# A change to a kernel

A Trainium2 kernel in Tile. Each change is traced through the code before it is run; then its result is given, and at the end why.

## The inputs

From the reference program:

~~~python
kernel_name = 'mk_recurrent_d1_jaxref_r4_34a3f0'
~~~

The reference program's inputs, by name, type and shape:

~~~text
L0_attn_x: float32 [4, 2048, 256]
L0_attn_Wq: float32 [256, 256]
L0_attn_bq: float32 [256]
L0_attn_Wk: float32 [256, 256]
L0_attn_bk: float32 [256]
L0_attn_Wv: float32 [256, 256]
L0_attn_bv: float32 [256]
L0_attn_gamma: float32 [1]
L0_ffn_w_gate: float32 [704, 256]
L0_ffn_w_up: float32 [704, 256]
L0_ffn_w_down: float32 [256, 704]
~~~

## The kernel

This version passes the check below. Lines that stand in the diff are not repeated here, as marked.

~~~python
from contextlib import ExitStack
import concourse.bass as bass
import concourse.tile as tile
from concourse import mybir
from concourse.masks import make_identity
from concourse._compat import with_exitstack
F32 = mybir.dt.float32
BF16 = mybir.dt.bfloat16
F16 = mybir.dt.float16
AF = mybir.ActivationFunctionType
ALU = mybir.AluOpType
AX = mybir.AxisListType
LN_EPS = 1e-5
ATT_EPS = 1e-6
MIN_SCALE = 1e-12
BLK = 16
F16_EXPONENT = 0x7C00
DOWN = 1.0 - 2.0**-24
@with_exitstack
def kernel_body(
    ctx: ExitStack,
    tc: tile.TileContext,
    x: bass.AP,
    wq: bass.AP,
    bq: bass.AP,
    wk: bass.AP,
    bk: bass.AP,
    wv: bass.AP,
    bv: bass.AP,
    gamma: bass.AP,
    w_gate: bass.AP,
    w_up: bass.AP,
    w_down: bass.AP,
    out: bass.AP,
):
    nc = tc.nc
    B, C, L = x.shape
    FF = w_gate.shape[0]
    P = 128
# ... lines 40 to 86 stand in the diff
    nc.gpsimd.memset(ones, 1.0)
    ones16 = const.tile([P, P], BF16, tag="ones16", name="ones16")
    nc.gpsimd.memset(ones16, 1.0)
    rows16 = []
    for i in range(2):
# ... lines 92 to 360 stand in the diff
            for k in range(KC):
# ... lines 362 to 367 stand in the diff
            nc.vector.scalar_tensor_tensor(
                G1[:, c, :], r_b, bqk_col[:, i : i + 1], ps[:, c, :], ALU.mult, ALU.add
            )
# ... lines 371 to 388 stand in the diff
            row = slice(32 * i, 32 * i + 1)
            m16 = alg.tile([P, L], BF16, tag="m16", name=f"m16_{b}_{i}", bufs=2)
            nc.vector.tensor_copy(m16, m_b)
# ... lines 392 to 454 stand in the diff
    'L0_attn_bq',
    'L0_attn_Wk',
    'L0_attn_bk',
    'L0_attn_Wv',
    'L0_attn_bv',
    'L0_attn_gamma',
    'L0_ffn_w_gate',
    'L0_ffn_w_up',
    'L0_ffn_w_down',
]
_OUTS = [((4, 2048, 256), 'float32')]
def kernel(**inputs):
    import numpy as _np
    import concourse.bacc as _bacc
    import concourse.tile as _tile
    from concourse import mybir as _mybir
    from concourse.bass_utils import run_bass_kernel_spmd as _run
    nc = _bacc.Bacc("TRN2", target_bir_lowering=False, num_devices=1)
    arrays, args = {}, []
    for name in _INS:
        a = _np.ascontiguousarray(inputs[name])
        arrays[f"in_{name}_dram"] = a
        args.append(nc.dram_tensor(f"in_{name}_dram", a.shape, _mybir.dt.from_np(a.dtype), kind="ExternalInput").ap())
    for i, (shape, dtype) in enumerate(_OUTS):
        dt = _mybir.dt.from_np(_np.dtype(dtype))
        args.append(nc.dram_tensor(f"out_{i}_dram", shape, dt, kind="ExternalOutput").ap())
    with _tile.TileContext(nc) as tc:
        kernel_body(tc, *args)
    r = _run(nc, [arrays], core_ids=[0])
    got = tuple(r.results[0][f"out_{i}_dram"] for i in range(len(_OUTS)))
    return got[0]
~~~

## The check

Each version is built for the chip and then run in the instruction-level simulator with its race detector on. The run must end, and the outputs must be finite and agree with the reference within bounds. A version can fail by a data race, a semaphore race, a deadlock, NaN or inf, wrong values, a read of memory that it has not written, or a refusal by the build. The simulator fills memory that was never written with NaN and refuses most reads of bytes that still belong to an earlier tile. Tile gives a tile its slot at its first write; tiles of one tag take their slots in the order in which the code first writes them, while other ready work may be reordered; a deadlock over slots is found when the kernel is built.

## Change 1, to the kernel above

~~~diff
--- before.py
+++ after.py
@@ -40,47 +40,65 @@
     T = 2
     GT = T * P
     NG = C // GT
+    N = B * NG
     KC = L // P
     NB = FF // 64
     NIC = (FF + P - 1) // P
+    HF = T * FF
     first_row = [min(ic * P, FF - P) for ic in range(NIC)]
+    I32 = mybir.dt.int32
+    U16 = mybir.dt.uint16
+    ctx.enter_context(tc.manual_schedule())
     const = ctx.enter_context(tc.tile_pool(name="const", bufs=1))
-    wide = ctx.enter_context(tc.tile_pool(name="wide", bufs=2))
     small = ctx.enter_context(tc.tile_pool(name="small", bufs=3))
-    roll = ctx.enter_context(tc.tile_pool(name="roll", bufs=NG + 3))
-    xin = ctx.enter_context(tc.tile_pool(name="xin", bufs=2 * NG))
+    tok = ctx.enter_context(tc.tile_pool(name="tok", bufs=1))
+    alg = ctx.enter_context(tc.tile_pool(name="alg", bufs=1))
     ps_tp = ctx.enter_context(tc.tile_pool(name="ps_tp", bufs=2, space=bass.MemoryType.PSUM))
     ps_gu = ctx.enter_context(tc.tile_pool(name="ps_gu", bufs=2, space=bass.MemoryType.PSUM))
     ps_od = ctx.enter_context(tc.tile_pool(name="ps_od", bufs=3, space=bass.MemoryType.PSUM))
     ps_gr = ctx.enter_context(tc.tile_pool(name="ps_gr", bufs=1, space=bass.MemoryType.PSUM))
-    setup_ctx = ExitStack()
-    setup = setup_ctx.enter_context(tc.tile_pool(name="setup", bufs=1))
-    def group_of(t: bass.AP, b: int, g: int) -> bass.AP:
+    def group_of(t: bass.AP, n: int) -> bass.AP:
+        b, g = divmod(n, NG)
         return t[b, g * GT : (g + 1) * GT, :].rearrange("(p t) d -> p t d", t=T)
     x_sb = {}
-    def load_x(b: int):
-        for g in range(NG):
-            xt = xin.tile([P, T, L], F32, tag="x", name=f"x_{b}_{g}")
-            nc.sync.dma_start(xt, group_of(x, b, g))
-            x_sb[b, g] = xt
+    def load_x(n: int):
+        if n < N:
+            xt = tok.tile([P, T, L], F32, tag="x", name=f"x_{n}", bufs=15)
+            nc.sync.dma_start(xt, group_of(x, n))
+            x_sb[n] = xt
+    chunks = [(j0, min(4, NB - j0)) for j0 in range(0, NB, 4)]
+    wgu_n = []
     load_x(0)
-    wgu_n = setup.tile([P, NB, L], F32, tag="wgu_n", name="wgu_n")
-    nc.scalar.dma_start(wgu_n[0:64], w_gate.rearrange("(j p) k -> p j k", p=64))
-    nc.scalar.dma_start(wgu_n[64:128], w_up.rearrange("(j p) k -> p j k", p=64))
-    wd_n = setup.tile([P, KC, FF], F32, tag="wd_n", name="wd_n")
-    nc.scalar.dma_start(wd_n, w_down.rearrange("(t p) i -> p t i", p=P))
+    for j0, nb in chunks:
+        w = tok.tile([P, HF], F32, tag="h", name=f"wgu_n{j0}", bufs=4)
+        rows = slice(j0 * 64, (j0 + nb) * 64)
+        for p0, part, queue in ((0, w_gate, nc.scalar), (64, w_up, nc.sync)):
+            queue.dma_start(
+                w[p0 : p0 + 64, 0 : nb * L].rearrange("p (j k) -> p j k", k=L),
+                part[rows, :].rearrange("(j p) k -> p j k", p=64),
+            )
+        wgu_n.append(w)
+    load_x(1)
+    load_x(2)
+    wd_n = tok.tile([P, HF], F32, tag="h", name="wd_n", bufs=4)
+    nc.sync.dma_start(
+        wd_n.rearrange("p (t i) -> p t i", t=KC), w_down.rearrange("(t p) i -> p t i", p=P)
+    )
+    load_x(3)
     wqk_n = const.tile([P, 2, KC, L], F32, tag="wqk_n", name="wqk_n")
-    nc.scalar.dma_start(wqk_n[:, 0], wq.rearrange("(t p) k -> p t k", p=P))
-    nc.scalar.dma_start(wqk_n[:, 1], wk.rearrange("(t p) k -> p t k", p=P))
+    nc.sync.dma_start(wqk_n[:, 0], wq.rearrange("(t p) k -> p t k", p=P))
+    nc.sync.dma_start(wqk_n[:, 1], wk.rearrange("(t p) k -> p t k", p=P))
+    load_x(4)
     wv_sb = const.tile([P, KC, L], F32, tag="wv", name="wv_sb")
-    nc.scalar.dma_start(wv_sb, wv.rearrange("(t p) k -> p t k", p=P))
+    nc.sync.dma_start(wv_sb, wv.rearrange("(t p) k -> p t k", p=P))
     bqk_col = const.tile([P, 2 * KC], F32, tag="bqk", name="bqk_col")
-    nc.scalar.dma_start(bqk_col[:, 0:KC], bq.rearrange("(c p) -> p c", p=P))
-    nc.scalar.dma_start(bqk_col[:, KC:], bk.rearrange("(c p) -> p c", p=P))
+    nc.sync.dma_start(bqk_col[:, 0:KC], bq.rearrange("(c p) -> p c", p=P))
+    nc.sync.dma_start(bqk_col[:, KC:], bk.rearrange("(c p) -> p c", p=P))
     bv_col = const.tile([P, KC], F32, tag="bv", name="bv_col")
-    nc.scalar.dma_start(bv_col, bv.rearrange("(c p) -> p c", p=P))
+    nc.sync.dma_start(bv_col, bv.rearrange("(c p) -> p c", p=P))
     gam = const.tile([P, 1], F32, tag="gam", name="gam")
-    nc.scalar.dma_start(gam, gamma.partition_broadcast(P))
+    nc.sync.dma_start(gam, gamma.partition_broadcast(P))
+    load_x(5)
     ident = const.tile([P, P], F32, tag="ident", name="ident")
     make_identity(nc, ident)
     ones = const.tile([P, P], F32, tag="ones", name="ones")
@@ -92,269 +110,301 @@
         r16 = const.tile([P, L], BF16, tag=f"rows{i}", name=f"rows{i}")
         nc.gpsimd.memset(r16, 0.0)
         rows16.append(r16)
-    def per_block(t: bass.AP, n: int) -> bass.AP:
-        return t.unsqueeze(2).to_broadcast([P, n, BLK])
-    def blocks(t: bass.AP) -> bass.AP:
-        return t.rearrange("p (n k) -> p n k", k=BLK)
-    def quantize(src: bass.AP, F: int, nm: str) -> bass.AP:
-        n = F // BLK
+    xns = []
+    for i in range(5):
+        xn = const.tile([P, T, L + 1], F32, tag=f"xn{i}", name=f"xn{i}")
+        nc.gpsimd.memset(xn[:, :, L : L + 1], 1.0)
+        xns.append(xn)
+    nc.scalar.activation(small.tile([P, 1], F32, tag="warm", name="warm"), ones[:, 0:1], AF.Silu)
+    def scaled(src: bass.AP, F: int, kind: str, nm: str):
+        n, a = F // BLK, src.shape[1]
+        most = {"x": T * L, "h": HF}[kind]
         groups = src.rearrange("p a (n k) -> p a n k", k=BLK)
-        sc = small.tile([P, n], F32, tag="sc", name=f"sc_{nm}")
+        sc = small.tile([P, most // BLK], F32, tag=f"sc{kind}", name=f"sc_{nm}")[:, 0:n]
         nc.vector.tensor_reduce(sc, groups, AX.X, ALU.max, apply_absolute_value=True)
         nc.vector.tensor_scalar(sc, sc, 1.0 / 6.0, MIN_SCALE, ALU.mult, ALU.max)
-        inv = small.tile([P, n], F32, tag="half", name=f"inv_{nm}")
+        inv = small.tile([P, most // BLK], F32, tag=f"inv{kind}", name=f"inv_{nm}", bufs=1)[:, 0:n]
         nc.vector.reciprocal(inv, sc)
         nc.vector.tensor_scalar(inv, inv, DOWN, None, ALU.mult)
-        y = wide.tile([P, F], F32, tag="ab", name=f"y_{nm}")
-        a = src.shape[1]
+        y = tok.tile([P, most], F32, tag=f"y{kind}", name=f"y_{nm}", bufs=2)[:, 0:F]
         nc.vector.tensor_tensor(
             y.rearrange("p (a n k) -> p a n k", a=a, k=BLK),
             groups,
             inv.rearrange("p (a n) -> p a n", a=a).unsqueeze(3).to_broadcast([P, a, n // a, BLK]),
             ALU.mult,
         )
-        t = wide.tile([P, F], F16, tag="sg", name=f"t_{nm}")
+        t = tok.tile([P, most], F16, tag=f"t{kind}", name=f"t_{nm}", bufs=2)[:, 0:F]
         upper = y.bitcast(BF16).rearrange("p (f two) -> p f two", two=2)[:, :, 1]
         nc.scalar.activation(t, upper, AF.Copy, scale=1.0 + 2.0**-9)
-        m = wide.tile([P, F], BF16, tag="f", name=f"m_{nm}")
-        U16 = mybir.dt.uint16
+        return sc, y, t, F, kind, nm
+    def rounded(state) -> bass.AP:
+        sc, y, t, F, kind, nm = state
+        n = F // BLK
+        most = {"x": T * L, "h": HF}[kind]
+        m = tok.tile([P, most], BF16, tag=f"m{kind}", name=f"m_{nm}")[:, 0:F]
         nc.vector.tensor_scalar(m.bitcast(U16), t.bitcast(U16), F16_EXPONENT, None, ALU.bitwise_and)
         nc.vector.tensor_scalar(m, m.bitcast(F16), 1.0, 96.0, ALU.max, ALU.mult)
-        q = wide.tile([P, F], BF16, tag="acc", name=f"q_{nm}")
+        q = tok.tile([P, most], BF16, tag=f"q{kind}", name=f"q_{nm}")[:, 0:F]
         nc.vector.tensor_tensor(q, m, t, ALU.add)
         nc.vector.tensor_tensor(q, q, m, ALU.subtract)
-        nc.vector.tensor_tensor(blocks(y), blocks(q), per_block(sc, n), ALU.mult)
+        nc.vector.tensor_tensor(
+            y.rearrange("p (n k) -> p n k", k=BLK),
+            q.rearrange("p (n k) -> p n k", k=BLK),
+            sc.unsqueeze(2).to_broadcast([P, n, BLK]),
+            ALU.mult,
+        )
         return y
-    def inv_sqrt(dst: bass.AP, v: bass.AP, nm: str):
+    def inv_sqrt(dst: bass.AP, v: bass.AP, eng, nm: str):
         shape = list(v.shape)
-        y = small.tile(shape, F32, tag=f"isq_y{shape[0]}", name=f"isq_y_{nm}", bufs=1)
-        r = small.tile(shape, F32, tag=f"isq_r{shape[0]}", name=f"isq_r_{nm}", bufs=1)
-        nc.scalar.activation(y, v, AF.Sqrt)
-        nc.vector.reciprocal(r, y)
-        nc.vector.tensor_tensor(r, r, v, ALU.mult)
-        nc.vector.tensor_tensor(y, y, r, ALU.add)
-        nc.vector.tensor_scalar(y, y, 0.5, None, ALU.mult)
-        nc.vector.reciprocal(dst, y)
-    stats = {}
-    def statistics(b: int):
-        mv = small.tile([P, NG * T, 2], F32, tag="mv", name=f"mv_{b}", bufs=2)
-        for g in range(NG):
-            for t in range(T):
-                st = small.tile([P, 6], F32, tag="bn", name=f"bn_{b}_{g}_{t}")
-                nc.vector.bn_stats(st, x_sb[b, g][:, t, :])
-                nc.vector.bn_aggr(mv[:, g * T + t, :], st)
-        ve = small.tile([P, NG * T], F32, tag="ve", name=f"ve_{b}", bufs=2)
+        y = small.tile(shape, F32, tag=f"isq_y{shape}", name=f"isq_y_{nm}")
+        r = small.tile(shape, F32, tag=f"isq_r{shape}", name=f"isq_r_{nm}")
+        nc.vector.tensor_scalar(y.bitcast(I32), v.bitcast(I32), 1, None, ALU.logical_shift_right)
+        nc.vector.tensor_scalar(
+            y.bitcast(I32), y.bitcast(I32), -1.0, float(0x5F3759DF), ALU.mult, ALU.add
+        )
+        for i in range(4):
+            eng.tensor_tensor(r, y, y, ALU.mult)
+            eng.tensor_tensor(r, r, v, ALU.mult)
+            eng.tensor_scalar(r, r, -0.5, 1.5, ALU.mult, ALU.add)
+            eng.tensor_tensor(y if i < 3 else dst, y, r, ALU.mult)
+    stats, xnt, xqt, hs, hq, gates = {}, {}, {}, {}, {}, {}
+    grams, whole = {}, {}
+    def statistics(n: int):
+        if n >= N:
+            return
+        mv = small.tile([P, T, 2], F32, tag="mv", name=f"mv_{n}")
+        st = small.tile([P, T, 6], F32, tag="bn", name=f"bn_{n}")
+        for t in range(T):
+            nc.vector.bn_stats(st[:, t, :], x_sb[n][:, t, :])
+        for t in range(T):
+            nc.vector.bn_aggr(mv[:, t, :], st[:, t, :])
+        ve = small.tile([P, T], F32, tag="ve", name=f"ve_{n}")
         nc.vector.tensor_scalar(ve, mv[:, :, 1], LN_EPS, None, ALU.add)
-        rstd = small.tile([P, NG * T], F32, tag="rstd", name=f"rstd_{b}", bufs=2)
-        inv_sqrt(rstd, ve, f"ln{b}")
-        stats[b] = mv, rstd
-    statistics(0)
-    wgu = const.tile([P, KC, NB * P], F32, tag="wgu", name="wgu")
-    for j0 in range(0, NB, 4):
-        nb = min(4, NB - j0)
-        wz = quantize(wgu_n[:, j0 : j0 + nb, :], nb * L, f"gu{j0}")
-        for c in range(KC):
-            tp = ps_tp.tile([P, 512], F32, tag="tp", name=f"tp_gu{j0}_{c}")
-            for j in range(nb):
-                nc.tensor.transpose(
-                    tp[:, j * P : (j + 1) * P], wz[:, j * L + c * P : j * L + (c + 1) * P], ident
-                )
-            nc.scalar.copy(wgu[:, c, j0 * P : (j0 + nb) * P], tp[:, : nb * P])
-    wdt = const.tile([P, NIC, L], F32, tag="wdt", name="wdt")
-    wdz = quantize(wd_n, KC * FF, "d")
-    for ic in range(NIC):
-        f0 = first_row[ic]
-        tp = ps_tp.tile([P, 512], F32, tag="tp", name=f"tp_d{ic}")
-        for t in range(KC):
-            nc.tensor.transpose(
-                tp[:, t * P : (t + 1) * P], wdz[:, t * FF + f0 : t * FF + f0 + P], ident
-            )
-        seen = ic * P - f0
-        if seen:
-            nc.vector.memset(wdt[0:seen, ic, :], 0.0)
-        nc.scalar.copy(wdt[seen:, ic, :], tp[seen:, :L])
-    wqkt = const.tile([P, KC, 2 * L], F32, tag="wqkt", name="wqkt")
-    for c in range(KC):
-        tp = ps_tp.tile([P, 512], F32, tag="tp", name=f"tp_qk{c}")
-        for s in range(2):
-            for t in range(KC):
-                o = s * L + t * P
-                nc.tensor.transpose(tp[:, o : o + P], wqk_n[:, s, t, c * P : (c + 1) * P], ident)
-        nc.scalar.copy(wqkt[:, c, :], tp)
-    nb_col = const.tile([P, 2 * KC], F32, tag="nb", name="nb_col")
-    nc.vector.tensor_scalar(nb_col, bqk_col, float(C), None, ALU.mult)
-    bv_b = const.tile([P, KC, P], F32, tag="bvb", name="bv_b")
-    for c in range(KC):
-        nc.scalar.activation(bv_b[:, c, :], ones, AF.Copy, scale=bv_col[:, c : c + 1])
-    setup_ctx.close()
-    alg = ctx.enter_context(tc.tile_pool(name="alg", bufs=1))
-    xns = []
-    for i in range(3):
-        xn = const.tile([P, T, L + 1], F32, tag=f"xn{i}", name=f"xn{i}")
-        nc.gpsimd.memset(xn[:, :, L : L + 1], 1.0)
-        xns.append(xn)
-    xnt, gates = {}, {}
-    def front(b: int, g: int, gram):
-        nm = f"{b}_{g}"
-        mv, rstd = stats[b]
-        xn = xns[(b * NG + g) % len(xns)]
+        rstd = small.tile([P, T], F32, tag="rstd", name=f"rstd_{n}")
+        inv_sqrt(rstd, ve, nc.gpsimd, f"ln{n}")
+        stats[n] = mv, rstd
+    def normalize(n: int):
+        if n >= N:
+            return
+        mv, rstd = stats.pop(n)
         for t in range(T):
-            i = g * T + t
             nc.vector.tensor_scalar(
-                xn[:, t, 0:L],
-                x_sb[b, g][:, t, :],
-                mv[:, i, 0:1],
-                rstd[:, i : i + 1],
+                xns[n % len(xns)][:, t, 0:L],
+                x_sb[n][:, t, :],
+                mv[:, t, 0:1],
+                rstd[:, t : t + 1],
                 ALU.subtract,
                 ALU.mult,
             )
+    def evict(dst: bass.AP, src: bass.AP):
+        nc.scalar.copy(dst, src)
+    def gram_step(n: int):
+        if n >= N:
+            return
+        b, g = divmod(n, NG)
+        if g == 0:
+            grams[b] = ps_gr.tile([P, 512], F32, tag="gram", name=f"gram_{b}")
+        xn = xns[n % len(xns)]
         for t in range(T):
             for c, o in ((0, 0), (1, L + 1)):
                 nc.tensor.matmul(
-                    gram[:, o : o + L + 1 - c * P],
+                    grams[b][:, o : o + L + 1 - c * P],
                     xn[:, t, c * P : (c + 1) * P],
                     xn[:, t, c * P : L + 1],
                     start=(g == 0 and t == 0 and c == 0),
                     stop=(g == NG - 1 and t == T - 1),
                     skip_group_check=True,
                 )
-        tp = ps_tp.tile([P, 512], F32, tag="tp", name=f"tp_xn{nm}")
+    def turn_xn(n: int):
+        if n >= N:
+            return
+        xn = xns[n % len(xns)]
+        tp = ps_tp.tile([P, 512], F32, tag="tp", name=f"tp_xn{n}")
         for c in range(KC):
             for t in range(T):
                 o = c * GT + t * P
                 nc.tensor.transpose(tp[:, o : o + P], xn[:, t, c * P : (c + 1) * P], ident)
-        xt = roll.tile([P, KC, GT], F32, tag="xnt", name=f"xnt_{nm}")
-        nc.scalar.copy(xt.rearrange("p c t -> p (c t)"), tp)
-        xnt[b, g] = xt
-        xq = quantize(xn[:, :, 0:L], T * L, f"x{nm}")
-        tp = ps_tp.tile([P, 512], F32, tag="tp", name=f"tp_xq{nm}")
+        xt = tok.tile([P, KC, GT], F32, tag="xnt", name=f"xnt_{n}", bufs=12)
+        evict(xt.rearrange("p c t -> p (c t)"), tp)
+        xnt[n] = xt
+    def scale_x(n: int):
+        return scaled(xns[n % len(xns)][:, :, 0:L], T * L, "x", f"x{n}") if n < N else None
+    x_on_grid = {}
+    def round_x(n: int, state):
+        if n < N:
+            x_on_grid[n] = rounded(state)
+    def turn_xq(n: int):
+        if n >= N:
+            return
+        xq = x_on_grid.pop(n)
+        tp = ps_tp.tile([P, 512], F32, tag="tp", name=f"tp_xq{n}")
         for c in range(KC):
             for t in range(T):
                 o = c * GT + t * P
                 s = t * L + c * P
                 nc.tensor.transpose(tp[:, o : o + P], xq[:, s : s + P], ident)
-        xqt = wide.tile([P, KC, GT], F32, tag="xqt", name=f"xqt_{nm}")
-        nc.scalar.copy(xqt.rearrange("p c t -> p (c t)"), tp)
-        h = wide.tile([P, T * FF], F32, tag="h", name=f"h_{nm}")
-        for t in range(T):
-            for j0 in range(0, NB, 4):
-                nb = min(4, NB - j0)
-                gu = ps_gu.tile([P, 512], F32, tag="gu", name=f"gu_{nm}_{t}_{j0}")
-                for c in range(KC):
-                    nc.tensor.matmul(
-                        gu[:, : nb * P],
-                        xqt[:, c, t * P : (t + 1) * P],
-                        wgu[:, c, j0 * P : (j0 + nb) * P],
-                        start=(c == 0),
-                        stop=(c == KC - 1),
-                    )
-                pair = gu[:, : nb * P].rearrange("p (j s f) -> p j s f", s=2, f=64)
-                si = wide.tile([P, 4, 64], F32, tag="si", name=f"si_{nm}_{t}_{j0}", bufs=3)
-                nc.scalar.activation(si[:, :nb, :], pair[:, :, 0, :], AF.Silu)
-                up = wide.tile([P, 4, 64], F32, tag="up", name=f"up_{nm}_{t}_{j0}", bufs=3)
-                nc.scalar.copy(up[:, :nb, :], pair[:, :, 1, :])
-                o = t * FF + j0 * 64
-                nc.gpsimd.tensor_tensor(
-                    h[:, o : o + nb * 64],
-                    si[:, :nb, :].rearrange("p j f -> p (j f)"),
-                    up[:, :nb, :].rearrange("p j f -> p (j f)"),
-                    ALU.mult,
-                )
-        return h
-    def back(b: int, g: int, h):
-        nm = f"{b}_{g}"
-        hq = quantize(h.rearrange("p (t f) -> p t f", t=T), T * FF, f"h{nm}")
-        hqt = wide.tile([P, NIC, GT], F32, tag="hqt", name=f"hqt_{nm}")
-        for i0 in range(0, NIC, 2):
-            tp = ps_tp.tile([P, 512], F32, tag="tp", name=f"tp_h{nm}_{i0}")
-            for i in range(2):
-                for t in range(T):
-                    o = i * GT + t * P
-                    s = t * FF + first_row[i0 + i]
-                    nc.tensor.transpose(tp[:, o : o + P], hq[:, s : s + P], ident)
-            nc.scalar.copy(hqt[:, i0 : i0 + 2, :].rearrange("p c t -> p (c t)"), tp)
-        od = ps_od.tile([P, T, L], F32, tag="od", name=f"dn_{nm}")
+        xt = tok.tile([P, KC, GT], F32, tag="xqt", name=f"xqt_{n}", bufs=2)
+        evict(xt.rearrange("p c t -> p (c t)"), tp)
+        xqt[n] = xt
+    def gate_up(n: int, t: int, j0: int, nb: int):
+        if n not in hs:
+            hs[n] = tok.tile([P, HF], F32, tag="h", name=f"h_{n}", bufs=4)
+        gu = ps_gu.tile([P, 512], F32, tag="gu", name=f"gu_{n}_{t}_{j0}")
+        for c in range(KC):
+            nc.tensor.matmul(
+                gu[:, : nb * P],
+                xqt[n][:, c, t * P : (t + 1) * P],
+                wgu[:, c, j0 * P : (j0 + nb) * P],
+                start=(c == 0),
+                stop=(c == KC - 1),
+            )
+        pair = gu[:, : nb * P].rearrange("p (j s f) -> p j s f", s=2, f=64)
+        si = tok.tile([P, 4, 64], F32, tag="si", name=f"si_{n}_{t}_{j0}", bufs=3)
+        nc.scalar.activation(si[:, :nb, :], pair[:, :, 0, :], AF.Silu)
+        up = tok.tile([P, 4, 64], F32, tag="up", name=f"up_{n}_{t}_{j0}", bufs=3)
+        nc.scalar.copy(up[:, :nb, :], pair[:, :, 1, :])
+        o = t * FF + j0 * 64
+        nc.gpsimd.tensor_tensor(
+            hs[n][:, o : o + nb * 64],
+            si[:, :nb, :].rearrange("p j f -> p (j f)"),
+            up[:, :nb, :].rearrange("p j f -> p (j f)"),
+            ALU.mult,
+        )
+    def scale_h(n: int):
+        return scaled(hs.pop(n).rearrange("p (t f) -> p t f", t=T), HF, "h", f"h{n}")
+    hqt = {}
+    def turn_h(n: int, i0: int):
+        if i0 == 0:
+            hqt[n] = tok.tile([P, NIC, GT], F32, tag="hqt", name=f"hqt_{n}", bufs=2)
+        tp = ps_tp.tile([P, 512], F32, tag="tp", name=f"tp_h{n}_{i0}")
+        for i in range(2):
+            for t in range(T):
+                o = i * GT + t * P
+                s = t * FF + first_row[i0 + i]
+                nc.tensor.transpose(tp[:, o : o + P], hq[n][:, s : s + P], ident)
+        evict(hqt[n][:, i0 : i0 + 2, :].rearrange("p c t -> p (c t)"), tp)
+    def down(n: int):
+        od = ps_od.tile([P, T, L], F32, tag="od", name=f"dn_{n}")
         for t in range(T):
             for ic in range(NIC):
                 nc.tensor.matmul(
                     od[:, t, :],
-                    hqt[:, ic, t * P : (t + 1) * P],
+                    hqt[n][:, ic, t * P : (t + 1) * P],
                     wdt[:, ic, :],
                     start=(ic == 0),
                     stop=(ic == NIC - 1),
                 )
-        gate = roll.tile([P, T, L], F32, tag="gate", name=f"gate_{nm}")
+        return od
+    def gate_of(n: int, od):
+        gate = tok.tile([P, T, L], F32, tag="gate", name=f"gate_{n}", bufs=8)
         nc.scalar.activation(gate, od, AF.Silu)
-        gates[b, g] = gate
-    def spread(t: bass.AP, nm: str) -> bass.AP:
-        wide_t = alg.tile([P, KC, P], F32, tag="spread", name=f"sp_{nm}", bufs=2)
-        ps = ps_od.tile([P, 512], F32, tag="od", name=f"pb_{nm}")
-        for c in range(KC):
-            nc.scalar.activation(wide_t[:, c, :], ones, AF.Copy, scale=t[:, c : c + 1])
-            nc.tensor.matmul(
-                ps[:, c * P : (c + 1) * P], wide_t[:, c, :], ident, start=True, stop=True
-            )
-        return ps[:, 0:L]
-    def attention(b: int, gram):
+        gates[n] = gate
+    def attend(n: int):
+        M, m_rows = whole[n // NG]
+        od = ps_od.tile([P, T, L], F32, tag="od", name=f"at_{n}")
+        xt = xnt.pop(n)
+        for t in range(T):
+            for c in range(KC):
+                nc.tensor.matmul(
+                    od[:, t, :],
+                    xt[:, c, t * P : (t + 1) * P],
+                    M[:, c, :],
+                    start=(c == 0),
+                    stop=False,
+                )
+            nc.tensor.matmul(od[:, t, :], ones16, m_rows, start=False, stop=True)
+        return od
+    def finish(n: int, od, adder):
+        gate = gates.pop(n)
+        nc.vector.tensor_tensor(gate, gate, od, ALU.mult)
+        adder.tensor_tensor(gate, gate, x_sb.pop(n), ALU.add)
+        nc.sync.dma_start(group_of(out, n), gate)
+    def spread_out(t: bass.AP, nm: str):
+        w = alg.tile([P, KC, P], F32, tag="spread", name=f"sp_{nm}")
+        for c in range(KC):
+            nc.scalar.activation(w[:, c, :], ones, AF.Copy, scale=t[:, c : c + 1])
+        return w
+    def spread_rows(dst: bass.AP, w: bass.AP, nm: str):
+        ps = ps_tp.tile([P, 512], F32, tag="tp", name=f"pb_{nm}")
+        for c in range(KC):
+            nc.tensor.matmul(ps[:, c * P : (c + 1) * P], w[:, c, :], ident, start=True, stop=True)
+        evict(dst, ps[:, 0:L])
+    def attention(b: int):
+        gram = grams[b]
         S = alg.tile([P, KC, L + 1], F32, tag="S", name=f"S_{b}")
-        nc.scalar.copy(S[:, 0, :], gram[:, 0 : L + 1])
-        nc.scalar.copy(S[:, 1, P : L + 1], gram[:, L + 1 : L + 2 + P])
-        ps = ps_od.tile([P, 512], F32, tag="od", name=f"pS_{b}")
+        evict(S[:, 0, :], gram[:, 0 : L + 1])
+        evict(S[:, 1, P : L + 1], gram[:, L + 1 : L + 2 + P])
+        w = spread_out(S[:, :, L], f"u{b}")
+        yield
+        ps = ps_tp.tile([P, 512], F32, tag="tp", name=f"pS_{b}")
         nc.tensor.transpose(ps[:, 0:P], S[:, 0, P:L], ident)
-        nc.scalar.copy(S[:, 1, 0:P], ps[:, 0:P])
-        ps = spread(S[:, :, L], f"u{b}")
-        u_b = alg.tile([P, L], F32, tag="ub", name=f"ub_{b}")
-        nc.scalar.copy(u_b, ps)
-        n2 = small.tile([P, 2 * KC], F32, tag="n2", name=f"n2_{b}")
-        ru = small.tile([P, 2 * KC], F32, tag="ru", name=f"ru_{b}")
+        evict(S[:, 1, 0:P], ps[:, 0:P])
+        u_b = alg.tile([P, L], F32, tag="row", name=f"ub_{b}", bufs=3)
+        spread_rows(u_b, w, f"u{b}")
+        yield
+        n2 = small.tile([P, 2 * KC], F32, tag="n2", name=f"n2_{b}", bufs=1)
+        ru = small.tile([P, 2 * KC], F32, tag="ru", name=f"ru_{b}", bufs=1)
         Q = alg.tile([P, KC, L], F32, tag="Q", name=f"Q_{b}")
-        for i in range(2 * KC):
-            s, t = divmod(i, KC)
-            ps = ps_od.tile([P, 512], F32, tag="od", name=f"px_{b}_{i}")
-            for k in range(KC):
-                nc.tensor.matmul(
-                    ps[:, 0 : L + 1],
-                    wqkt[:, k, i * P : (i + 1) * P],
-                    S[:, k, :],
-                    start=(k == 0),
-                    stop=(k == KC - 1),
-                )
-            prod = alg.tile([P, L], F32, tag="prod", name=f"prod_{b}_{i}", bufs=2)
-            nc.vector.scalar_tensor_tensor(
-                prod,
-                ps[:, 0:L],
-                1.0,
-                wqk_n[:, s, t, :],
-                ALU.mult,
-                ALU.mult,
-                accum_out=n2[:, i : i + 1],
-            )
-            nc.vector.tensor_copy(ru[:, i : i + 1], ps[:, L : L + 1])
+        for s in range(2):
+            xs = []
+            for t in range(KC):
+                i = s * KC + t
+                ps = ps_od.tile([P, 512], F32, tag="od", name=f"px_{b}_{i}")
+                for k in range(KC):
+                    nc.tensor.matmul(
+                        ps[:, 0 : L + 1],
+                        wqkt[:, k, i * P : (i + 1) * P],
+                        S[:, k, :],
+                        start=(k == 0),
+                        stop=(k == KC - 1),
+                    )
+                xs.append(ps)
+            yield
+            for t in range(KC):
+                i = s * KC + t
+                ps = xs[t]
+                prod = alg.tile([P, L], F32, tag="prod", name=f"prod_{b}_{i}")
+                nc.vector.scalar_tensor_tensor(
+                    prod,
+                    ps[:, 0:L],
+                    1.0,
+                    wqk_n[:, s, t, :],
+                    ALU.mult,
+                    ALU.mult,
+                    accum_out=n2[:, i : i + 1],
+                )
+                nc.vector.tensor_copy(ru[:, i : i + 1], ps[:, L : L + 1])
+                if s == 0:
+                    nc.vector.scalar_tensor_tensor(
+                        Q[:, t, :], u_b, bqk_col[:, i : i + 1], ps[:, 0:L], ALU.mult, ALU.add
+                    )
             if s == 0:
-                nc.vector.scalar_tensor_tensor(
-                    Q[:, t, :], u_b, bqk_col[:, i : i + 1], ps[:, 0:L], ALU.mult, ALU.add
-                )
-        r = small.tile([P, 2 * KC], F32, tag="r", name=f"r_{b}")
+                yield
+        r = small.tile([P, 2 * KC], F32, tag="r", name=f"r_{b}", bufs=1)
         nc.vector.tensor_tensor(r, ru, nb_col, ALU.add)
         nc.vector.tensor_tensor(ru, ru, r, ALU.add)
         nc.vector.tensor_tensor(ru, ru, bqk_col, ALU.mult)
         nc.vector.tensor_tensor(n2, n2, ru, ALU.add)
-        inv = small.tile([P, 2 * KC], F32, tag="invn", name=f"inv_{b}")
-        inv_sqrt(inv, n2, f"n{b}")
-        nc.vector.tensor_tensor(r, r, inv, ALU.mult)
+        inv = small.tile([P, 2 * KC], F32, tag="invn", name=f"inv_{b}", bufs=1)
+        inv_sqrt(inv, n2, nc.gpsimd, f"n{b}")
+        nc.gpsimd.tensor_tensor(r, r, inv, ALU.mult)
+        yield
+        yield
         for t in range(KC):
             nc.vector.tensor_scalar(Q[:, t, :], Q[:, t, :], inv[:, t : t + 1], None, ALU.mult)
-        ps = ps_od.tile([P, KC, L], F32, tag="od", name=f"pq_{b}")
+        w = spread_out(r[:, 0:KC], f"r{b}")
+        yield
+        ps = ps_tp.tile([P, KC, L], F32, tag="tp", name=f"pq_{b}")
         for k in range(KC):
             for t in range(KC):
                 nc.tensor.transpose(
                     ps[:, k, t * P : (t + 1) * P], Q[:, t, k * P : (k + 1) * P], ident
                 )
         R = alg.tile([P, KC, L], F32, tag="R", name=f"R_{b}")
-        nc.scalar.copy(R, ps)
-        ps = spread(r[:, 0:KC], f"r{b}")
-        r_b = alg.tile([P, L], F32, tag="rb", name=f"rb_{b}")
-        nc.scalar.copy(r_b, ps)
+        evict(R, ps)
+        r_b = alg.tile([P, L], F32, tag="row", name=f"rb_{b}", bufs=3)
+        spread_rows(r_b, w, f"r{b}")
+        yield
         ps = ps_od.tile([P, KC, L], F32, tag="od", name=f"pa_{b}")
         for c in range(KC):
             j = slice(L + c * P, L + (c + 1) * P)
@@ -362,6 +412,7 @@
                 nc.tensor.matmul(
                     ps[:, c, :], wqkt[:, k, j], R[:, k, :], start=(k == 0), stop=(k == KC - 1)
                 )
+        yield
         G1 = alg.tile([P, KC, L], F32, tag="G1", name=f"G1_{b}")
         for c in range(KC):
             i = KC + c
@@ -371,18 +422,37 @@
             nc.vector.tensor_scalar(
                 G1[:, c, :], G1[:, c, :], inv[:, i : i + 1], 1.0, ALU.mult, ALU.add
             )
+        yield
         ps = ps_od.tile([P, 2, L], F32, tag="od", name=f"pg_{b}")
-        for k in range(KC):
-            nc.tensor.matmul(ps[:, 0, :], ones, G1[:, k, :], start=(k == 0), stop=(k == KC - 1))
-        for k in range(KC):
-            nc.tensor.matmul(
-                ps[:, 1, :], bv_b[:, k, :], G1[:, k, :], start=(k == 0), stop=(k == KC - 1)
-            )
-        tg = alg.tile([P, L], F32, tag="tg", name=f"tg_{b}")
+        for i in range(2):
+            for k in range(KC):
+                nc.tensor.matmul(
+                    ps[:, i, :],
+                    bv_b[:, k, :] if i else ones,
+                    G1[:, k, :],
+                    start=(k == 0),
+                    stop=(k == KC - 1),
+                )
+        pm = ps_od.tile([P, KC, L], F32, tag="od", name=f"pm_{b}")
+        for c in range(KC):
+            for k in range(KC):
+                nc.tensor.matmul(
+                    pm[:, c, :],
+                    wv_sb[:, k, c * P : (c + 1) * P],
+                    G1[:, k, :],
+                    start=(k == 0),
+                    stop=(k == KC - 1),
+                )
+        tg = alg.tile([P, L], F32, tag="row", name=f"tg_{b}", bufs=3)
         nc.vector.scalar_tensor_tensor(tg, r_b, ATT_EPS, ps[:, 0, :], ALU.mult, ALU.add)
         nc.vector.reciprocal(tg, tg)
         nc.vector.tensor_scalar(tg, tg, gam, None, ALU.mult)
-        m_b = alg.tile([P, L], F32, tag="mb", name=f"mb_{b}")
+        M = alg.tile([P, KC, L], F32, tag="M", name=f"M_{b}", bufs=2)
+        nc.vector.tensor_tensor(M, pm, tg.unsqueeze(1).to_broadcast([P, KC, L]), ALU.mult)
+        for c in range(KC):
+            d = M[:, c, c * P : (c + 1) * P]
+            nc.gpsimd.tensor_tensor(d, d, ident, ALU.add)
+        m_b = alg.tile([P, L], F32, tag="row", name=f"mb_{b}", bufs=3)
         nc.vector.tensor_tensor(m_b, tg, ps[:, 1, :], ALU.mult)
         r16 = rows16[b % 2]
         for i in range(3):
@@ -392,63 +462,149 @@
             nc.gpsimd.tensor_copy(r16[row, :], m16[row, :])
             if i < 2:
                 nc.vector.tensor_tensor(m_b, m_b, m16, ALU.subtract)
-        ps = ps_od.tile([P, KC, L], F32, tag="od", name=f"pm_{b}")
-        for c in range(KC):
-            for k in range(KC):
-                nc.tensor.matmul(
-                    ps[:, c, :],
-                    wv_sb[:, k, c * P : (c + 1) * P],
-                    G1[:, k, :],
-                    start=(k == 0),
-                    stop=(k == KC - 1),
-                )
-        M = alg.tile([P, KC, L], F32, tag="M", name=f"M_{b}", bufs=2)
-        nc.vector.tensor_tensor(
-            M, ps, tg.unsqueeze(1).to_broadcast([P, KC, L]), ALU.mult
-        )
-        for c in range(KC):
-            d = M[:, c, c * P : (c + 1) * P]
-            nc.vector.tensor_tensor(d, d, ident, ALU.add)
-        return M, r16
-    def finish(b: int, g: int, M, m_rows):
-        od = ps_od.tile([P, T, L], F32, tag="od", name=f"at_{b}_{g}")
-        xt, gate = xnt.pop((b, g)), gates.pop((b, g))
-        for t in range(T):
-            for c in range(KC):
-                nc.tensor.matmul(
-                    od[:, t, :],
-                    xt[:, c, t * P : (t + 1) * P],
-                    M[:, c, :],
-                    start=(c == 0),
-                    stop=False,
-                )
-            nc.tensor.matmul(od[:, t, :], ones16, m_rows, start=False, stop=True)
-        nc.vector.tensor_tensor(gate, gate, od, ALU.mult)
-        nc.gpsimd.tensor_tensor(gate, gate, x_sb.pop((b, g)), ALU.add)
-        nc.sync.dma_start(group_of(out, b, g), gate)
-    order = [(b, g) for b in range(B) for g in range(NG)]
-    grams, whole = {}, {}
-    def start(b: int, g: int):
-        if g == 0:
-            grams[b] = ps_gr.tile([P, 512], F32, tag="gram", name=f"gram_{b}")
-        h = front(b, g, grams[b])
-        if g == NG - 1:
-            whole[b] = attention(b, grams[b])
-        return h
-    h = start(0, 0)
-    for i, (b, g) in enumerate(order):
-        ahead = start(*order[i + 1]) if i + 1 < len(order) else None
-        back(b, g, h)
-        h = ahead
-        if b > 0 and 1 <= g <= NG // 2:
-            finish(b - 1, 2 * g - 2, *whole[b - 1])
-            finish(b - 1, 2 * g - 1, *whole[b - 1])
-        if b + 1 < B and g == NG // 2:
-            load_x(b + 1)
-        if b + 1 < B and g == NG // 2 + 1:
-            statistics(b + 1)
-    for g in range(NG):
-        finish(B - 1, g, *whole[B - 1])
+        whole[b] = M, r16
+    wgu = const.tile([P, KC, NB * P], F32, tag="wgu", name="wgu")
+    def scale_gu(i: int):
+        nb = chunks[i][1]
+        return scaled(wgu_n[i][:, 0 : nb * L].unsqueeze(1), nb * L, "h", f"gu{i}")
+    def turn_gu(i: int, wz):
+        j0, nb = chunks[i]
+        for c in range(KC):
+            tp = ps_tp.tile([P, 512], F32, tag="tp", name=f"tp_gu{j0}_{c}")
+            for j in range(nb):
+                nc.tensor.transpose(
+                    tp[:, j * P : (j + 1) * P], wz[:, j * L + c * P : j * L + (c + 1) * P], ident
+                )
+            evict(wgu[:, c, j0 * P : (j0 + nb) * P], tp[:, : nb * P])
+    wdt = const.tile([P, NIC, L], F32, tag="wdt", name="wdt")
+    def turn_d(wdz):
+        for ic in range(NIC):
+            f0 = first_row[ic]
+            tp = ps_tp.tile([P, 512], F32, tag="tp", name=f"tp_d{ic}")
+            for t in range(KC):
+                nc.tensor.transpose(
+                    tp[:, t * P : (t + 1) * P], wdz[:, t * FF + f0 : t * FF + f0 + P], ident
+                )
+            seen = ic * P - f0
+            if seen:
+                nc.gpsimd.memset(wdt[0:seen, ic, :], 0.0)
+            evict(wdt[seen:, ic, :], tp[seen:, :L])
+    wqkt = const.tile([P, KC, 2 * L], F32, tag="wqkt", name="wqkt")
+    def turn_qk():
+        for c in range(KC):
+            tp = ps_tp.tile([P, 512], F32, tag="tp", name=f"tp_qk{c}")
+            for s in range(2):
+                for t in range(KC):
+                    o = s * L + t * P
+                    nc.tensor.transpose(
+                        tp[:, o : o + P], wqk_n[:, s, t, c * P : (c + 1) * P], ident
+                    )
+            evict(wqkt[:, c, :], tp)
+    nb_col = const.tile([P, 2 * KC], F32, tag="nb", name="nb_col")
+    bv_b = const.tile([P, KC, P], F32, tag="bvb", name="bv_b")
+    def spread_biases():
+        nc.gpsimd.tensor_scalar(nb_col, bqk_col, float(C), None, ALU.mult)
+        for c in range(KC):
+            nc.scalar.activation(bv_b[:, c, :], ones, AF.Copy, scale=bv_col[:, c : c + 1])
+    statistics(0)
+    w0 = scale_gu(0)
+    normalize(0)
+    gram_step(0)
+    turn_xn(0)
+    s0 = scale_x(0)
+    turn_gu(0, rounded(w0))
+    round_x(0, s0)
+    turn_xq(0)
+    for t in range(T):
+        gate_up(0, t, *chunks[0])
+    w1 = scale_gu(1)
+    statistics(1)
+    turn_gu(1, rounded(w1))
+    for t in range(T):
+        gate_up(0, t, *chunks[1])
+    normalize(1)
+    w2 = scale_gu(2)
+    gram_step(1)
+    turn_xn(1)
+    s1 = scale_x(1)
+    turn_gu(2, rounded(w2))
+    for t in range(T):
+        gate_up(0, t, *chunks[2])
+    round_x(1, s1)
+    turn_xq(1)
+    statistics(2)
+    normalize(2)
+    gram_step(2)
+    turn_xn(2)
+    s2 = scale_x(2)
+    statistics(3)
+    round_x(2, s2)
+    normalize(3)
+    statistics(4)
+    turn_qk()
+    for t in range(T):
+        for chunk in chunks:
+            gate_up(1, t, *chunk)
+    turn_xq(2)
+    wd = scaled(wd_n.unsqueeze(1), HF, "h", "d")
+    h_state = scale_h(0)
+    wdz = rounded(wd)
+    hq[0] = rounded(h_state)
+    gram_step(3)
+    turn_xn(3)
+    s3 = scale_x(3)
+    h_state = scale_h(1)
+    round_x(3, s3)
+    hq[1] = rounded(h_state)
+    normalize(4)
+    statistics(5)
+    spread_biases()
+    load_x(6)
+    load_x(7)
+    load_x(8)
+    att = None
+    for s in range(2, N + 2):
+        load_x(s + 7)
+        if s < N:
+            for t in range(T):
+                for chunk in chunks:
+                    gate_up(s, t, *chunk)
+        if s == 2:
+            turn_d(wdz)
+        n = s - 2
+        turn_h(n, 0)
+        turn_h(n, 2)
+        gram_step(s + 2)
+        turn_h(n, 4)
+        hq.pop(n)
+        turn_xn(s + 2)
+        if s + 2 < N and (s + 2) % NG == NG - 1:
+            att = attention((s + 2) // NG)
+        if att:
+            next(att, None)
+        if s < N:
+            h_state = scale_h(s)
+        od = down(n)
+        if att:
+            next(att, None)
+        s_x = scale_x(s + 2)
+        gate_of(n, od)
+        turn_xq(s + 1)
+        f = s - 8
+        od = attend(f) if f >= 0 else None
+        if att:
+            next(att, None)
+        if s < N:
+            hq[s] = rounded(h_state)
+        if od is not None:
+            finish(f, od, nc.gpsimd)
+        if att:
+            next(att, None)
+        round_x(s + 2, s_x)
+        normalize(s + 3)
+        statistics(s + 4)
+    for f in range(N - 6, N):
+        finish(f, attend(f), nc.vector)
 _INS = [
     'L0_attn_x',
     'L0_attn_Wq',
~~~

### Trace

1. Hunks in order.
- Setup: adds `N`, `HF`, `tc.manual_schedule()`; replaces pools `wide`, `roll`, `xin`, `setup` with `tok` and an earlier `alg`. Weight loads share tag "h" (4 slots); "x" has 15 slots.
- Quantizer: split into `scaled` and `rounded`, tags y/t/m/q per kind, y and t with 2 slots.
- `inv_sqrt`: shift seed plus four Newton steps on GpSimd.
- Front and back: split into `statistics`, `normalize`, `gram_step`, `turn_xn`, `turn_xq`, `gate_up`, `turn_h`, `down`, `attend`, `finish`.
- `attention`: becomes a generator; its PSUM tiles move between "tp" and "od"; row tiles share tag "row" (3).
- Tail: `M` and `pm` move up; weight helpers; a hand-written prologue and a loop `for s in range(2, N + 2)`.

2. Numbers. B=4, C=2048, L=256 give GT=256, NG=8, N=32, KC=2. The calls `turn_h(n, 0)`, `2`, `4` and `*chunks[2]` imply NIC=6 and three chunks. FF is `w_gate.shape[0]`, 704 in the input list (NB=11, HF=1408), and makes the `seen` case meaningful. A chunk of 4*256=1024 columns fits HF, and `wd_n` is KC*FF = HF exactly.

3. Does SBUF hold it, at FF=704? const: 4096+2048+28+512+512+256+1024+10280+11264+6144+4096+16+1024 = 41300. tok: x 30720, h 22528, yx 4096, yh 11264, tx 2048, th 5632, m and q 7680, xnt 24576, xqt 4096, si/up 6144, hqt 12288, gate 16384 = 147456. alg: 2056+1024+3072+2048+1024+2048+2048+4096+1024 = 18440. small is about 3000 with padding. The total is near 210400 against about 208 KiB, as the Trainium skill's SBUF page gives the usable size. It fits narrowly. PSUM is 2+2+3+1 = 8 banks, which fits.

4. Are the weight bytes in "h" replaced too early? Order of first writes: wgu_n0, wgu_n4, wgu_n8, wd_n, h_0, h_1, … `h_0` needs wgu_n0, whose readers sit in `scale_gu(0)`, earlier. h_1, h_2 and h_3 follow chunks 1 and 2 and `wd_n`, all read in the prologue by `scaled`. In the loop h_4 needs h_0, popped by `scale_h(0)`. This tag closes.

5. Does attention finish in time? Its yields are: after `w`, after `u_b`, after px(s=0), after the s==0 consumers, after px(s=1), two bare, after the second `w`, after `r_b`, after pa, after G1: eleven. Each step has four `next` calls. `attention(0)` starts at s=5 (s+2=7); calls 1-4, 5-8, 9-12 fall in s=5, 6, 7. The twelfth, at the end of s=7, sets `whole[0]`, and `attend(0)` runs at s=8. The last batch starts at s=29, ends at 31, and `attend(24)` is at s=32. This closes.

6. Gram bank: one slot. gram_1 starts in `gram_step(8)` at s=6; both evictions of gram_0 run in the first `next` at s=5. Its `start` is set only for g=0, t=0, c=0, which suits the bank-wide bit clear the Trainium skill's PSUM page describes; the columns 0..256 and 257..385 are disjoint. "od": at s=13 `at_5` plus two px make three; at s=14 px2, px3 and dn make three, consumed at the next calls. That closes.

7. Are xn buffers overwritten early? `normalize(s + 3)` at step s replaces xn of s-2; `scale_x`, `gram_step`, `turn_xn` of s+2 precede it and use another index. xn of s-2 was last read at s-4. The ones column was memset and is never rewritten.

8. "x": `load_x(s + 7)` at s=8 needs the slot of x_0, read last by `finish(0)` later in step 8. The sync queue waits there; the GpSimd add of `finish(0)` needs nothing issued later on sync, since its gate comes from ACT and VectorE. A stall, then release; no cycle. "gate" with 8 slots: gate at s-2 needs gate s-10, stored in step s-2.

9. `inv_sqrt`: the shift is on int32 bits, the mult/add in fp32 rounds the seed by tens of units, and four Newton steps absorb that. Operands are SBUF, so GpSimd is legal; PSUM reads in `finish` and `M` stay on VectorE.

10. "yh", two slots. Now y_h1, from the prologue line `h_state = scale_h(1)`: which slot is free? `wdz = rounded(wd)` returns y_d, read only by `turn_d(wdz)` under `if s == 2:`. `hq[0]` is y_h0, read by `turn_h(0, …)`, after `turn_d`. Neither reader precedes y_h1 in the code.

11. Can those readers still run while VectorE waits to write y_h1? PE order after that point: `gate_up(2, …)` six times (T=2 by three chunks), then `turn_d`. `gu` has two banks, so the third `gu` tile needs the first drained by ACT's Silu and copy. ACT order under `manual_schedule`: the `nc.scalar.activation(t, upper, …)` of `scale_h(1)` comes first, then `spread_biases`, then the Silu and copy of `gate_up(2)`. That activation reads y_h1.

12. The ring is then: VectorE's y_h1 write waits for `turn_d`'s transposes; these queue on PE behind the third `gu` matmul; that waits for ACT's drain; ACT stands at the activation that reads y_h1. The Trainium skill's PSUM page gives strict FIFO for ACT and VectorE, and its TensorE page keeps matmuls in program order, so issue in code order cannot get past this. Could reordering escape? If the engines were allowed to reorder, `turn_d` might run and free the slot; but `tc.manual_schedule()` reads as keeping the written order. How that call treats ready work is not printed, which leaves some doubt.

13. Steady state of the same tag: `scale_h(s)` at step s comes after `turn_h(s - 2, …)`, so two slots suffice; only the prologue holds y_d, y_h0 and y_h1 together. "yx" has y_{s+2} written after `turn_xq(s)` of step s-1, so it holds. "xqt" and "hqt" close likewise.

14. Weighing: space, PSUM, xn reuse and the attention timing hold. The single fault met is the third live "yh" tile in a two-slot tag before its first reader, closing a ring over VectorE, ACT and PE at the first loop step. The forecast is a slot deadlock, expected when the kernel is built, unless the written order is not binding.

Verdict before the run: it deadlocks (chance of passing: 20 in 100).

### Result

The version deadlocked.

~~~text
DeadlockException: Deadlock detected!
Tile x_15_1881 (needed by I-1882, InstDMACopy from kernel.py::67) is waiting for a slot of tag 'x' of pool 'tok' (bufs=15); all of that tag's slots are held by x_0_81, x_10_912, x_11_1080, x_12_1248, x_13_1447, x_14_1660, x_1_92, x_2_94, x_3_98, x_4_103, x_5_114, x_6_713, x_7_715, x_8_717, x_9_719.
Tile gu_2_0_8_738 (needed by I-739, InstMatmult from kernel.py::254) is waiting for a slot of tag 'gu' of pool 'ps_gu' (bufs=2); all of that tag's slots are held by gu_2_0_0_722, gu_2_0_4_730.
Tile y_h1_661 (needed by I-662, InstTensorTensor from kernel.py::130) is waiting for a slot of tag 'yh' of pool 'tok' (bufs=2); all of that tag's slots are held by y_d_606, y_h0_616.
If the tiles on a line above must be live at the same time, raise bufs= for their tag or give some of them another tag.
  line 637, in kernel: with _tile.TileContext(nc) as tc:
~~~

## Trying a fix

Steps 10 to 12 found it: y_h1_661 waits for tag yh, whose two slots y_d_606 and y_h0_616 hold, while gu_2_0_8_738 stands before `turn_d(wdz)` on PE. The repair here places y_d's reader before `scale_h(1)`; a third slot would strain step 3's space.

~~~diff
--- before.py
+++ after.py
@@ -551,4 +551,5 @@
     wdz = rounded(wd)
     hq[0] = rounded(h_state)
+    turn_d(wdz)
     gram_step(3)
     turn_xn(3)
@@ -570,6 +571,4 @@
                 for chunk in chunks:
                     gate_up(s, t, *chunk)
-        if s == 2:
-            turn_d(wdz)
         n = s - 2
         turn_h(n, 0)
~~~

With `turn_d(wdz)` ahead of `scale_h(1)`, y_h1 takes y_d's slot, and y_h2 takes that of y_h0 after `turn_h(0, …)`. The transposes need only `rounded(wd)` and the two tp banks, each drained by ACT at once. No bytes are added. x_15 waits for `finish(0)`, which needs nothing later on the sync queue, so it should clear. What remains is a hidden fault, such as the narrow SBUF total or wrong values. Chance of passing: 77 in 100.

The patched version passed the check.

The pass confirms that the written order of `turn_d(wdz)` was the fault, and that the `x_15` and `gu` waits clear with it; the patched version was not run on a chip. The patch cures the fault and keeps two "yh" slots. It gives up deferring these transposes behind `gate_up(2, …)`, and also puts them ahead of `gram_step(3)`; directly before `h_state = scale_h(1)` is a later place, untested.

## Why change 1 failed

Rule: when all slots of its tag are held, a tile gets a slot only after the last use of an earlier holder, so under a binding written order that use has to be reachable without the waiting write. This comes from the code and the message, with the strict FIFO of ACT and VectorE that step 12 cites. Before the change, the `turn_d` transposes stood directly after `wdz = quantize(wd_n, KC * FF, "d")`, ahead of every call of `quantize` on `xn` or `h`.

On a chip. The build stops while the instructions are being ordered, so no program exists and nothing reaches a chip.

The trace in hindsight. Steps 10 to 12 decided it and hold. In step 14 the words "before its first reader" are loose: the activation in `scaled` reads `y_d` early, and what holds the slot is the last reader, `turn_d`. The const, tok and alg sums recount to 41300, 147456 and 18440.

Step 12's doubt is settled: the written order held for this ring. Step 3 rested on an estimate for `small`; the patched version adds no tile and was built, so the space suffices, though the pass does not confirm that number. Step 8's stall at `x_15` appeared in the message because the ring kept its release from being reached. The attention timing of step 5 ran in the patched version and closed.

To carry over. When a change hand-orders a prologue ahead of a pipelined loop, count the tiles of each tag written there before the first one's last reader, one-time weight tiles included. Then follow what the reader's engine must pass first, down to the PSUM slots and the engine that drains them.
